# A change to a kernel

A Trainium2 kernel in Tile for eight cores. Each change is traced through the code before it is run; then its result is given, and at the end why.

## The inputs

From the reference program:

~~~python
kernel_name = 'mk_sandwich_d1_jaxref_r4_15874d'
~~~

The reference program's inputs, by name, type and shape, before any split over the cores:

~~~text
L0_attn_x: bfloat16 [4, 512, 1024]
L0_attn_w_qkv: bfloat16 [1536, 1024]
L0_attn_b_qkv: bfloat16 [1536]
L0_attn_w_o: bfloat16 [1024, 1024]
L0_attn_b_o: bfloat16 [1024]
L0_ffn_gate_w: bfloat16 [8, 1024]
L0_ffn_base_w: bfloat16 [1024, 1024]
L0_ffn_base_b: bfloat16 [1024]
L0_ffn_lora_A: bfloat16 [8, 16, 1024]
L0_ffn_lora_B: bfloat16 [8, 1024, 16]
~~~

## The kernel

This version passes the check below. Lines that stand in the diff are not repeated here, as marked.

~~~python
import math
from contextlib import ExitStack
import ml_dtypes
import numpy as np
# ... lines 5 to 11 stand in the diff
    get_dma_mask_from_physical,
    logical_to_physical_core_id,
)
BF = mybir.dt.bfloat16
F32 = mybir.dt.float32
ACT = mybir.ActivationFunctionType
ALU = mybir.AluOpType
AX = mybir.AxisListType
GROUPS = [list(range(8))]
EPS = 1e-5
def input_shard_spec():
    return {
        "L0_attn_x": (("core_a", "core_b"), None, None),
        "L0_attn_w_o": (("core_a", "core_b", "hbm"), None),
        "L0_ffn_base_w": (("core_a", "core_b", "hbm"), None),
        "L0_ffn_lora_A": (("core_a", "core_b", "hbm"), None, None),
        "L0_ffn_lora_B": (None, ("core_a", "core_b", "hbm"), None),
    }
def _consts():
    p = np.arange(128)
    t = np.arange(512)
    inv = 1.0 / 10000.0 ** (np.arange(0, 32, 2, dtype=np.float32) / 32)
    ang = t[None, :].astype(np.float32) * inv[(p % 32) // 2][:, None]
    cos = np.cos(ang)
    sin = np.sin(ang) * np.where(p % 2 == 0, -1.0, 1.0)[:, None]
# ... lines 37 to 53 stand in the diff
    x = ins["L0_attn_x"]
    w_qkv, b_qkv = ins["L0_attn_w_qkv"], ins["L0_attn_b_qkv"]
    w_o, b_o = ins["L0_attn_w_o"], ins["L0_attn_b_o"]
    gate_w = ins["L0_ffn_gate_w"]
# ... lines 58 to 89 stand in the diff
                out=wos[:, a, :, :].rearrange("p g (j d) -> p g j d", j=4),
                in_=wor[:, a * 512 : (a + 1) * 512].rearrange(
# ... lines 92 to 145 stand in the diff
                op0=ALU.subtract, op1=ALU.mult,
            )
            pt = ps.tile([128, 8, 128], BF, name="pt", tag="t")
            for kt in range(8):
# ... lines 150 to 261 stand in the diff
                        in1=ct[:, C_MASK + 512 - w : C_MASK + 512],
# ... lines 263 to 279 stand in the diff
                q0 = kt * 128
                w = 512 - q0
                for jp in range(2):
                    st = ps.tile([128, 2, 512], F32, name="st", tag="big")
# ... lines 284 to 317 stand in the diff
                taken, transfers = 0, []
                for half in range(2):
                    dst = logical_to_physical_core_id(
                        base + (rank & ~1) + half, arm.node_id_4, trn_type="TRN2"
                    )
                    free = get_dma_mask_from_physical(arm.pa.phys, dst) & ~taken
                    mine = [e for e in range(16) if free >> e & 1][:8]
                    mask = sum(1 << e for e in mine)
                    taken |= mask
                    pa = PhysicalAddress.from_phys(dst)
                    transfers.append(
# ... lines 329 to 380 stand in the diff
                )
            x2T = wk.tile([128, 8, 128], BF, name="x2T")
# ... lines 383 to 394 stand in the diff
            nc.vector.max(out=mx[:], in_=lg[:])
            ix = wk.tile([128, 8], mybir.dt.uint32, name="ix")
            nc.vector.max_index(out=ix[:], in_max=mx[:], in_values=lg[:])
            ixf = wk.tile([128, 2], F32, name="ixf")
            nc.vector.tensor_copy(out=ixf[:], in_=ix[:, 0:2])
            gsc = wk.tile([128, 4], F32, name="gsc")
            nc.vector.tensor_sub(out=gsc[:, 0:1], in0=mx[:, 1:2], in1=mx[:, 0:1])
            nc.scalar.activation(out=gsc[:, 1:2], in_=gsc[:, 0:1], func=ACT.Exp)
            nc.vector.tensor_scalar(
                out=gsc[:, 2:3], in0=gsc[:, 1:2], scalar1=0.5, scalar2=0.5,
                op0=ALU.mult, op1=ALU.add,
            )
            w12 = wk.tile([128, 2], F32, name="w12")
            nc.vector.reciprocal(out=w12[:, 0:1], in_=gsc[:, 2:3])
            nc.vector.tensor_mul(out=w12[:, 1:2], in0=w12[:, 0:1], in1=gsc[:, 1:2])
            wf = wk.tile([128, 2, 8], F32, name="wf")
            for i in range(2):
                nc.vector.tensor_scalar(
                    out=wf[:, i, :], in0=iota[:], scalar1=ixf[:, i : i + 1],
                    scalar2=w12[:, i : i + 1], op0=ALU.is_equal, op1=ALU.mult,
                )
            wf2 = wk.tile([128, 8], F32, name="wf2")
            nc.vector.tensor_add(out=wf2[:], in0=wf[:, 0, :], in1=wf[:, 1, :])
            hs = wk.tile([128, 8, 16], BF, name="hs")
            nc.vector.tensor_mul(
# ... lines 420 to 455 stand in the diff
~~~

## The check

Each version is built for the chip and then run in the instruction-level simulator with its race detector on. The run must end, and the outputs must be finite and agree with the reference within bounds. A version can fail by a data race, a semaphore race, a deadlock, NaN or inf, wrong values, a read of memory that it has not written, or a refusal by the build. The simulator fills memory that was never written with NaN and refuses most reads of bytes that still belong to an earlier tile. Tile gives a tile its slot at its first write; tiles of one tag take their slots in the order in which the code first writes them, while other ready work may be reordered; a deadlock over slots is found when the kernel is built.

## Change 1, to the kernel above

~~~diff
--- before.py
+++ after.py
@@ -5,7 +5,6 @@
 import concourse.bass as bass
 import concourse.tile as tile
 from concourse import mybir
-from concourse.kernels.custom_comms.mesh import tile_mesh_allgather_device
 from concourse.kernels.custom_comms.operand import DstId, remote_transfer
 from concourse.libnrt import (
     PhysicalAddress,
@@ -37,17 +36,20 @@
     perm = np.zeros((128, 128), np.float32)
     perm[p ^ 1, p] = 1.0
     ident = np.eye(128, dtype=np.float32)
+    keep = np.where(p[None, :] >= p[:, None], 3e38, 0.0)
     mask = np.zeros((128, 512), np.float32)
     mask[:, 384:] = np.where(p[None, :] > p[:, None], -1e30, 0.0)
     negsel = np.zeros((128, 128), np.float32)
     negsel[p % 32 == 0, :] = -1.0
-    ones = np.ones((128, 512), np.float32)
-    return np.concatenate([ident, perm, cos, sin, mask, negsel, ones], 1).astype(
-        ml_dtypes.bfloat16
-    )
-C_ID, C_PERM, C_COS, C_SIN, C_MASK, C_SEL, C_ONE, C_END = np.cumsum(
-    [0, 128, 128, 512, 512, 512, 128, 512]
+    blk = (p[:, None] // 32 == np.arange(4)[None, :]).astype(np.float32)
+    ones = np.ones((128, 128), np.float32)
+    first = np.concatenate([ident, perm, ones], 1)
+    second = np.concatenate([cos, sin, keep, keep, blk, negsel, mask], 1)
+    return np.concatenate([first, second], 1).astype(ml_dtypes.bfloat16)
+C_ID, C_PERM, C_ONE, C_COS, C_SIN, C_KEEP, C_BLK, C_SEL, C_MASK, C_END = np.cumsum(
+    [0, 128, 128, 128, 512, 512, 256, 4, 128, 512]
 ).tolist()
+SAFE = 29.0
 def kernel(tc, ins, outs):
     nc = tc.nc
     out = outs[0]
@@ -58,32 +60,90 @@
     base_w, base_b = ins["L0_ffn_base_w"], ins["L0_ffn_base_b"]
     lora_A, lora_B = ins["L0_ffn_lora_A"], ins["L0_ffn_lora_B"]
     scale = 1.0 / math.sqrt(32.0)
+    of = out.rearrange("b s d -> (b s) d")
     ctab = nc.inline_tensor(_consts(), name="ctab")
-    hh = nc.sync.partition_id() % 2
+    hs_sp = nc.sync.partition_id() % 2
+    hs_act = nc.scalar.partition_id() % 2
     with (
         tc.sbuf_pool(name="sb", bufs=1) as sb,
-        tc.sbuf_pool(name="wk", bufs=2) as wk,
         tc.psum_pool(name="ps", bufs=2) as ps,
-        ExitStack() as es,
         nc.allow_low_precision("bf16 intermediates"),
         nc.allow_non_contiguous_dma("small weights"),
+        ExitStack() as es,
+        ExitStack() as early,
     ):
-        ea = es.enter_context(tc.sbuf_pool(name="ea", bufs=1))
+        ea = early.enter_context(tc.sbuf_pool(name="ea", bufs=1))
+        wk = early.enter_context(tc.sbuf_pool(name="wk", bufs=2))
+        nc.scalar.preload_act_table_set("natural_log_exp_and_others")
         xs = ea.tile([128, 4, 1024], BF, name="xs")
+        ct = sb.tile([128, C_END], BF, name="ct")
+        wq = ea.tile([128, 6, 1024], BF, name="wq")
+        wor = ea.tile([128, 1024], BF, name="wor")
+        wbs = ea.tile([128, 1024], BF, name="wbs")
+        las = ea.tile([16, 1024], BF, name="las")
+        lbs = ea.tile([128, 8, 16], BF, name="lbs")
+        gws = ea.tile([8, 1024], BF, name="gws")
+        brq = ea.tile([1, 768], BF, name="brq")
+        brow = ea.tile([1, 512], BF, name="brow")
+        borow = sb.tile([1, 2, 1024], BF, name="borow")
+        xo = sb.tile([128, 2, 1024], BF, name="xo")
+        def load_x(t):
+            nc.sync.dma_start(out=xs[:, t, :], in_=x[0, t * 128 : (t + 1) * 128, :])
+        nc.scalar.dma_start(out=ct[:, 0:C_COS], in_=ctab[:, 0:C_COS])
         for t in range(4):
-            nc.sync.dma_start(out=xs[:, t, :], in_=x[0, t * 128 : (t + 1) * 128, :])
-        ct = sb.tile([128, C_END], BF, name="ct")
-        nc.scalar.dma_start(out=ct[:], in_=ctab[:, :])
+            load_x(t)
+        for i in range(2):
+            nc.scalar.dma_start(
+                out=wq[:, 4 + i, :],
+                in_=w_qkv[bass.ds(hs_act * 128 + 1024 + 256 * i, 128), :],
+            )
+        def load_q(g):
+            rows = w_qkv[bass.ds(hs_sp * 512, 512), :]
+            nc.sync.dma_start(
+                out=wq[:, g, :],
+                in_=rows.rearrange("(j g d) i -> g j d i", j=4, g=4)[g],
+            )
+        load_q(0)
+        nc.scalar.dma_start(out=ct[:, C_COS:], in_=ctab[:, C_COS:])
+        nc.scalar.dma_start(
+            out=brq[:, 0:512], in_=b_qkv[bass.ds(hs_act * 512, 512)].unsqueeze(0)
+        )
+        for i in range(2):
+            nc.scalar.dma_start(
+                out=brq[:, 512 + 128 * i : 640 + 128 * i],
+                in_=b_qkv[bass.ds(hs_act * 128 + 1024 + 256 * i, 128)].unsqueeze(0),
+            )
+        for g in range(1, 4):
+            load_q(g)
+        nc.sync.dma_start(out=wor[:], in_=w_o[:, :])
+        nc.sync.dma_start(out=wbs[:], in_=base_w[:, :])
+        nc.sync.dma_start(out=las[:], in_=lora_A[0, :, :])
+        nc.sync.dma_start(out=gws[:], in_=gate_w[:, :])
+        nc.sync.dma_start(out=lbs[:], in_=lora_B[:, :, :].rearrange("e o r -> o e r"))
+        nc.sync.dma_start(out=borow[:, 0, :], in_=b_o[:].unsqueeze(0))
+        nc.sync.dma_start(out=borow[:, 1, :], in_=base_b[:].unsqueeze(0))
+        for t in range(2):
+            nc.sync.dma_start(
+                out=xo[:, t, :], in_=x[0, bass.ds(hs_sp * 256 + t * 128, 128), :]
+            )
         ident = ct[:, C_ID : C_ID + 128]
-        wq = ea.tile([128, 6, 1024], BF, name="wq")
-        nc.sync.dma_start(out=wq[:, 4, :], in_=w_qkv[bass.ds(hh * 128 + 1024, 128), :])
-        nc.sync.dma_start(out=wq[:, 5, :], in_=w_qkv[bass.ds(hh * 128 + 1280, 128), :])
-        for j in range(4):
-            nc.sync.dma_start(
-                out=wq[:, j, :], in_=w_qkv[bass.ds(hh * 512 + j * 128, 128), :]
-            )
-        wor = ea.tile([128, 1024], BF, name="wor")
-        nc.scalar.dma_start(out=wor[:], in_=w_o[:, :])
+        one128 = ct[0:1, C_ONE : C_ONE + 128]
+        expo = sb.tile([128, 2], F32, name="expo")
+        nc.gpsimd.memset(expo[:, 0:1], -0.5)
+        nc.gpsimd.memset(expo[:, 1:2], -1.0)
+        mT = ea.tile([128, 4, 512], BF, name="mT")
+        nc.gpsimd.memset(mT[:], 0.0)
+        mpad = ea.tile([128, 4, 128], BF, name="mpad")
+        nc.gpsimd.memset(mpad[:], 0.0)
+        iota = sb.tile([128, 8], F32, name="iota")
+        nc.gpsimd.iota(
+            iota[:], pattern=[[1, 8]], base=0, channel_multiplier=0,
+            allow_small_or_imprecise_dtypes=True,
+        )
+        nc.gpsimd.tensor_copy(
+            out=brow[:].rearrange("p (g j d) -> p g j d", j=4, g=4),
+            in_=brq[:, 0:512].rearrange("p (j g d) -> p g j d", j=4, g=4),
+        )
         wos = ea.tile([128, 2, 4, 128], BF, name="wos")
         for a in range(2):
             nc.gpsimd.tensor_copy(
@@ -92,54 +152,40 @@
                     "p (j g d) -> p g j d", j=4, g=4
                 ),
             )
-        wbs = ea.tile([128, 1024], BF, name="wbs")
-        nc.scalar.dma_start(out=wbs[:], in_=base_w[:, :])
-        las = ea.tile([16, 1024], BF, name="las")
-        nc.scalar.dma_start(out=las[:], in_=lora_A[0, :, :])
-        lbs = ea.tile([128, 8, 16], BF, name="lbs")
-        nc.scalar.dma_start(out=lbs[:], in_=lora_B[:, :, :].rearrange("e o r -> o e r"))
-        gws = ea.tile([8, 1024], BF, name="gws")
-        nc.scalar.dma_start(out=gws[:], in_=gate_w[:, :])
-        brow = sb.tile([1, 768], BF, name="brow")
-        brq = sb.tile([1, 512], BF, name="brq")
-        nc.sync.dma_start(out=brq[:], in_=b_qkv[bass.ds(hh * 512, 512)].unsqueeze(0))
-        nc.gpsimd.tensor_copy(
-            out=brow[:, 0:512].rearrange("p (g j d) -> p g j d", j=4, g=4),
-            in_=brq[:].rearrange("p (j g d) -> p g j d", j=4, g=4),
-        )
-        nc.sync.dma_start(
-            out=brow[:, 512:640], in_=b_qkv[bass.ds(hh * 128 + 1024, 128)].unsqueeze(0)
-        )
-        nc.sync.dma_start(
-            out=brow[:, 640:768], in_=b_qkv[bass.ds(hh * 128 + 1280, 128)].unsqueeze(0)
-        )
-        borow = sb.tile([1, 2, 1024], BF, name="borow")
-        nc.scalar.dma_start(out=borow[:, 0, :], in_=b_o[:].unsqueeze(0))
-        nc.scalar.dma_start(out=borow[:, 1, :], in_=base_b[:].unsqueeze(0))
-        xo = sb.tile([128, 2, 1024], BF, name="xo")
-        for t in range(2):
-            nc.sync.dma_start(
-                out=xo[:, t, :], in_=x[0, bass.ds(hh * 256 + t * 128, 128), :]
-            )
-        mhalf = sb.tile([128, 4], F32, name="mhalf")
-        nc.gpsimd.memset(mhalf[:], -0.5)
+        pack_o = ea.tile([128, 1024], BF, name="pack_o")
+        pack_f = ea.tile([128, 1280], BF, name="pack_f")
+        ag_o = sb.tile([128, 8, 1024], BF, name="ag_o")
+        ag_f = sb.tile([128, 8, 1280], BF, name="ag_f")
+        xa = [sb.tile([128, 2, 256], BF, name=f"xa{g}") for g in range(4)]
+        gath = [sb.tile([128, 7, 1024], BF, name=f"gath{t}") for t in range(2)]
+        cc = es.enter_context(
+            tc.collective(
+                replica_groups=GROUPS,
+                shared_outs=[ag_o[:], ag_f[:]]
+                + [a[:] for a in xa]
+                + [a[:] for a in gath],
+                sems=8,
+            )
+        )
+        s_ago, s_agf = cc.sems[0:2]
+        s_xa, s_out = cc.sems[2:6], cc.sems[6:8]
         def mm(o, l, r, start=True, stop=True):
             nc.tensor.matmul(o, l, r, start=start, stop=stop, skip_group_check=True)
-        def ln_stats(src, name, t):
+        def ln_stats(halves, name):
             st = wk.tile([128, 2, 6], F32, name="st_" + name)
-            nc.vector.bn_stats(out=st[:, 0, :], in_=src[:, 0:512])
-            nc.vector.bn_stats(out=st[:, 1, :], in_=src[:, 512:1024])
+            for i, h in enumerate(halves):
+                nc.vector.bn_stats(out=st[:, i, :], in_=h)
             mv = wk.tile([128, 2], F32, name="mv_" + name)
             nc.vector.bn_aggr(out=mv[:], in_=st[:].rearrange("p a b -> p (a b)"))
             rs = wk.tile([128, 2], F32, name="rs_" + name)
             nc.gpsimd.tensor_scalar_add(rs[:, 0:1], mv[:, 1:2], EPS)
             nc.gpsimd.tensor_tensor(
-                out=rs[:, 1:2], in0=rs[:, 0:1], in1=mhalf[:, 0:1], op=ALU.pow
+                out=rs[:, 1:2], in0=rs[:, 0:1], in1=expo[:, 0:1], op=ALU.pow
             )
             return mv[:, 0:1], rs[:, 1:2]
         xT = ea.tile([128, 8, 512], BF, name="xT")
         for t in range(4):
-            mean, rstd = ln_stats(xs[:, t, :], "ln1", t)
+            mean, rstd = ln_stats([xs[:, t, 0:512], xs[:, t, 512:1024]], "ln1")
             xl = wk.tile([128, 1024], BF, name="xl")
             nc.vector.tensor_scalar(
                 out=xl[:], in0=xs[:, t, :], scalar1=mean, scalar2=rstd,
@@ -150,112 +196,77 @@
                 nc.tensor.transpose(
                     pt[:, kt, :], xl[:, kt * 128 : (kt + 1) * 128], ident
                 )
-            nc.vector.tensor_copy(out=xT[:, :, t * 128 : (t + 1) * 128], in_=pt[:])
-        wqT = ea.tile([128, 4, 8, 4, 32], BF, name="wqT")
-        wkT = ea.tile([128, 2, 8, 128], BF, name="wkT")
-        for rt in (4, 5, 0, 1, 2, 3):
+            if t % 2:
+                nc.scalar.copy(out=xT[:, :, t * 128 : (t + 1) * 128], in_=pt[:])
+            else:
+                nc.vector.tensor_copy(out=xT[:, :, t * 128 : (t + 1) * 128], in_=pt[:])
+        wqT = [ea.tile([128, 8, 128], BF, name=f"wqT{i}") for i in range(6)]
+        def turn(src, dst, eng):
             pt = ps.tile([128, 8, 128], BF, name="pt", tag="t")
             for kt in range(8):
-                nc.tensor.transpose(
-                    pt[:, kt, :], wq[:, rt, kt * 128 : (kt + 1) * 128], ident
-                )
-            if rt >= 4:
-                nc.scalar.copy(out=wkT[:, rt - 4, :, :], in_=pt[:])
+                nc.tensor.transpose(pt[:, kt, :], src(kt), ident)
+            if eng == "act":
+                nc.scalar.copy(out=dst, in_=pt[:])
             else:
-                nc.scalar.copy(
-                    out=wqT[:, :, :, rt, :],
-                    in_=pt[:].rearrange("p k (g d) -> p g k d", g=4),
-                )
-        pack_o = sb.tile([128, 1024], BF, name="pack_o")
-        pack_f = sb.tile([128, 1280], BF, name="pack_f")
-        pt = ps.tile([128, 8, 128], BF, name="pt", tag="t")
-        for a in range(2):
-            for g in range(4):
-                nc.tensor.transpose(pt[:, a * 4 + g, :], wos[:, a, g, :], ident)
-        nc.scalar.copy(out=pack_o[:], in_=pt[:].rearrange("p a b -> p (a b)"))
-        pt = ps.tile([128, 8, 128], BF, name="pt", tag="t")
-        for kt in range(8):
-            nc.tensor.transpose(pt[:, kt, :], wbs[:, kt * 128 : (kt + 1) * 128], ident)
-        nc.scalar.copy(out=pack_f[:, 0:1024], in_=pt[:].rearrange("p a b -> p (a b)"))
-        pt = ps.tile([128, 8, 128], BF, name="pt", tag="t")
-        for kt in range(8):
-            nc.tensor.transpose(
-                pt[:, 0, kt * 16 : (kt + 1) * 16],
-                las[:, kt * 128 : (kt + 1) * 128], ident[0:16, 0:16],
-            )
-            nc.tensor.transpose(
-                pt[:, 2, kt * 8 : (kt + 1) * 8],
-                gws[:, kt * 128 : (kt + 1) * 128], ident[0:8, 0:8],
-            )
-        nc.tensor.transpose(
-            pt[:, 1, :], lbs[:].rearrange("p e r -> p (e r)"), ident
-        )
-        nc.scalar.copy(
-            out=pack_f[:, 1024:1280], in_=pt[:, 0:2, :].rearrange("p a b -> p (a b)")
-        )
-        gT = sb.tile([128, 8, 8], BF, name="gT")
-        nc.scalar.copy(out=gT[:].rearrange("p a b -> p (a b)"), in_=pt[:, 2, 0:64])
-        ag_o = sb.tile([128, 8, 1024], BF, name="ag_o")
-        ag_f = sb.tile([128, 8, 1280], BF, name="ag_f")
-        tile_mesh_allgather_device(
-            tc, ag_o[:], pack_o[:], "R p f -> S p R f", replica_groups=GROUPS
-        )
-        tile_mesh_allgather_device(
-            tc, ag_f[:], pack_f[:], "R p f -> S p R f", replica_groups=GROUPS
-        )
-        pb = ps.tile([128, 5], F32, name="pb", tag="t")
+                nc.vector.tensor_copy(out=dst, in_=pt[:])
+        def turn_q(i, eng):
+            turn(lambda kt: wq[:, i, kt * 128 : (kt + 1) * 128], wqT[i][:], eng)
+        for i in (4, 0, 5):
+            turn_q(i, "act")
+        pb = ps.tile([128, 5], F32, name="pb", tag="o")
         one1 = ct[0:1, C_ONE : C_ONE + 1]
         for g in range(4):
             mm(pb[:, g : g + 1], brow[:, g * 128 : (g + 1) * 128], one1)
-        mm(pb[:, 4:5], brow[:, 512:640], one1)
+        mm(pb[:, 4:5], brq[:, 512:640], one1)
         bcol = sb.tile([128, 5], F32, name="bcol")
         nc.vector.tensor_copy(out=bcol[:], in_=pb[:])
-        qk = sb.tile([128, 5, 512], BF, name="qk")
+        qk = [ea.tile([128, 512], BF, name=f"qk{g}") for g in range(5)]
+        sq = [ea.tile([128, 512], BF, name=f"sq{g}") for g in range(5)]
         cosT, sinT = ct[:, C_COS : C_COS + 512], ct[:, C_SIN : C_SIN + 512]
-        for g in (4, 0, 1, 2, 3):
-            pq = ps.tile([128, 512], F32, name="pq", tag="o")
+        def project(g, eng):
+            pq = ps.tile([128, 512], F32, name="pq", tag="t")
             for kt in range(8):
-                if g == 4:
-                    l = wkT[:, 0, kt, :]
-                else:
-                    l = wqT[:, g, kt, :, :].rearrange("p j d -> p (j d)")
-                mm(pq[:], l, xT[:, kt, :], kt == 0, kt == 7)
+                mm(pq[:], wqT[g][:, kt, :], xT[:, kt, :], kt == 0, kt == 7)
             qb = wk.tile([128, 512], BF, name="qb")
-            nc.scalar.activation(
-                out=qb[:], in_=pq[:], func=ACT.Identity, bias=bcol[:, g : g + 1]
-            )
+            if eng == "act":
+                nc.scalar.activation(
+                    out=qb[:], in_=pq[:], func=ACT.Identity, bias=bcol[:, g : g + 1]
+                )
+            else:
+                nc.vector.tensor_scalar(
+                    out=qb[:], in0=pq[:], scalar1=bcol[:, g : g + 1], scalar2=None,
+                    op0=ALU.add,
+                )
             pr = ps.tile([128, 512], F32, name="pr", tag="t")
             mm(pr[:], ct[:, C_PERM : C_PERM + 128], qb[:])
+            nc.gpsimd.tensor_mul(out=sq[g][:], in0=qb[:], in1=qb[:])
             t1 = wk.tile([128, 512], BF, name="t1")
             nc.vector.tensor_mul(out=t1[:], in0=qb[:], in1=cosT)
             t2 = wk.tile([128, 512], BF, name="t2")
             nc.vector.tensor_mul(out=t2[:], in0=pr[:], in1=sinT)
-            nc.vector.tensor_add(out=qk[:, g, :], in0=t1[:], in1=t2[:])
-        vs = sb.tile([128, 4, 128], BF, name="vs")
+            nc.vector.tensor_add(out=qk[g][:], in0=t1[:], in1=t2[:])
+        project(4, "act")
+        project(0, "act")
+        vs = ea.tile([128, 4, 128], BF, name="vs")
         pv = ps.tile([128, 4, 128], F32, name="pv", tag="o")
         for t in range(4):
+            mm(pv[:, t, :], one128, brq[:, 640:768], True, False)
             for kt in range(8):
                 mm(
-                    pv[:, t, :], xT[:, kt, t * 128 : (t + 1) * 128], wkT[:, 1, kt, :],
-                    kt == 0, False,
-                )
-            mm(pv[:, t, :], ct[0:1, C_ONE : C_ONE + 128], brow[:, 640:768], False, True)
-        nc.scalar.copy(out=vs[:], in_=pv[:])
-        aT = sb.tile([128, 2, 4, 256], BF, name="aT")
-        mpads = []
-        for i in range(2):
-            mp = sb.tile([128, 4, 128], BF, name=f"mpad{i}")
-            nc.gpsimd.memset(mp[:], 0.0)
-            mpads.append(mp)
-        kT = qk[:, 4, :]
-        for g in range(4):
+                    pv[:, t, :], xT[:, kt, t * 128 : (t + 1) * 128], wqT[5][:, kt, :],
+                    False, kt == 7,
+                )
+        nc.vector.tensor_copy(out=vs[:], in_=pv[:])
+        kT = qk[4]
+        aT = [ea.tile([128, 2, 256], BF, name=f"aT{g}") for g in range(4)]
+        def row_max(g):
             m32 = wk.tile([128, 4, 4], F32, name="m32")
             for qt in range(4):
                 w = (qt + 1) * 128
                 for j in range(4):
                     js = slice(32 * j, 32 * j + 32)
                     s = ps.tile([128, 512], F32, name="s", tag="t")
-                    mm(s[:, 0:w], qk[js, g, qt * 128 : w], kT[js, 0:w])
+                    mm(s[:, 0:w], qk[g][js, qt * 128 : w], kT[js, 0:w])
                     junk = wk.tile([128, 512], BF, name="junk")
                     nc.vector.tensor_tensor_reduce(
                         out=junk[:, 0:w], in0=s[:, 0:w],
@@ -263,17 +274,17 @@
                         scale=1.0, scalar=-3e38, op0=ALU.add, op1=ALU.max,
                         accum_out=m32[:, qt, j : j + 1],
                     )
-            mp = mpads[g % 2]
             nc.gpsimd.tensor_copy(
-                out=mp[:].rearrange("p q (j r) -> p q j r", j=4)[:, :, :, 0], in_=m32[:]
+                out=mpad[:].rearrange("p q (j r) -> p q j r", j=4)[:, :, :, 0],
+                in_=m32[:],
             )
             pm = ps.tile([128, 512], BF, name="pm", tag="t")
             for qt in range(4):
                 nc.tensor.transpose(
-                    pm[:, qt * 128 : (qt + 1) * 128], mp[:, qt, :], ident
-                )
-            mT = wk.tile([128, 512], BF, name="mT")
-            nc.vector.tensor_copy(out=mT[:], in_=pm[:])
+                    pm[:, qt * 128 : (qt + 1) * 128], mpad[:, qt, :], ident
+                )
+            nc.vector.tensor_copy(out=mT[:, g, :], in_=pm[:])
+        def attend(g, use_max):
             po = ps.tile([128, 512], F32, name="po", tag="o")
             pz = ps.tile([128, 512], F32, name="pz", tag="o")
             for kt in range(4):
@@ -284,34 +295,116 @@
                     for jj in range(2):
                         j = jp * 2 + jj
                         js = slice(32 * j, 32 * j + 32)
-                        mm(st[:, jj, 0:w], kT[js, q0 : q0 + 128], qk[js, g, q0:512], True, False)
-                        mm(st[:, jj, 0:w], ct[js, C_SEL : C_SEL + 128], mT[js, q0:512], False, True)
+                        mm(
+                            st[:, jj, 0:w], kT[js, q0 : q0 + 128], qk[g][js, q0:512],
+                            True, not use_max,
+                        )
+                        if use_max:
+                            mm(
+                                st[:, jj, 0:w], ct[js, C_SEL : C_SEL + 128],
+                                mT[js, g, q0:512], False, True,
+                            )
                     pT = wk.tile([128, 2, 512], BF, name="pT", bufs=6)
                     nc.scalar.activation(
                         out=pT[:, :, 0:w], in_=st[:, :, 0:w], func=ACT.Exp, scale=scale
                     )
-                    nc.gpsimd.affine_select(
-                        out=pT[:, :, 0:128], in_=pT[:, :, 0:128],
-                        pattern=[[0, 2], [1, 128]], compare_op=ALU.is_ge, fill=0.0,
-                        base=0, channel_multiplier=-1,
+                    nc.vector.tensor_tensor(
+                        out=pT[:, :, 0:128], in0=pT[:, :, 0:128],
+                        in1=ct[:, C_KEEP : C_KEEP + 256].rearrange(
+                            "p (a b) -> p a b", a=2
+                        ),
+                        op=ALU.min,
                     )
                     for jj in range(2):
                         j = jp * 2 + jj
                         js = slice(32 * j, 32 * j + 32)
                         mm(po[js, q0:512], vs[:, kt, js], pT[:, jj, 0:w], kt == 0, kt == 3)
-                        mm(pz[js, q0:512], ct[:, C_ONE : C_ONE + 32], pT[:, jj, 0:w], kt == 0, kt == 3)
-            lz = wk.tile([128, 512], F32, name="lz")
-            nc.scalar.activation(out=lz[:], in_=pz[:], func=ACT.Ln)
-            rz = wk.tile([128, 512], F32, name="rz")
-            nc.scalar.activation(out=rz[:], in_=lz[:], func=ACT.Exp, scale=-1.0)
+                        mm(
+                            pz[js, q0:512], ct[:, C_ONE : C_ONE + 32], pT[:, jj, 0:w],
+                            kt == 0, kt == 3,
+                        )
+            zs = wk.tile([128, 512], F32, name="zs", bufs=1)
+            nc.vector.tensor_copy(out=zs[:], in_=pz[:])
+            rz = wk.tile([128, 512], F32, name="rz", bufs=1)
+            nc.gpsimd.tensor_tensor(
+                out=rz[:], in0=zs[:], in1=expo[:, 1:2].to_broadcast([128, 512]),
+                op=ALU.pow,
+            )
             nc.vector.tensor_mul(
-                out=aT[:, :, g, :],
-                in0=po[:].rearrange("p (h t) -> p h t", h=2),
-                in1=rz[:].rearrange("p (h t) -> p h t", h=2),
-            )
-        xa = sb.tile([128, 2, 4, 256], BF, name="xa")
-        with tc.collective(replica_groups=GROUPS, shared_outs=[xa[:]], sems=1, stream="pair") as cc:
-            (recv,) = cc.sems
+                out=aT[g][:].rearrange("p h t -> p (h t)"), in0=po[:], in1=rz[:]
+            )
+        turn(
+            lambda i: wos[:, i // 4, i % 4, :],
+            pack_o[:].rearrange("p (a b) -> p a b", a=8), "dve",
+        )
+        cc.remote_dma_broadcast_einops(
+            ag_o[:], pack_o[:], remote_sem=s_ago, repeat="R p f -> S p R f"
+        )
+        turn(
+            lambda kt: wbs[:, kt * 128 : (kt + 1) * 128],
+            pack_f[:, 0:1024].rearrange("p (a b) -> p a b", a=8), "dve",
+        )
+        pt = ps.tile([128, 8, 128], BF, name="pt", tag="t")
+        for kt in range(8):
+            nc.tensor.transpose(
+                pt[:, 0, kt * 16 : (kt + 1) * 16],
+                las[:, kt * 128 : (kt + 1) * 128], ident[0:16, 0:16],
+            )
+            nc.tensor.transpose(
+                pt[:, 2, kt * 8 : (kt + 1) * 8],
+                gws[:, kt * 128 : (kt + 1) * 128], ident[0:8, 0:8],
+            )
+        nc.tensor.transpose(pt[:, 1, :], lbs[:].rearrange("p e r -> p (e r)"), ident)
+        nc.vector.tensor_copy(
+            out=pack_f[:, 1024:1280], in_=pt[:, 0:2, :].rearrange("p a b -> p (a b)")
+        )
+        gT = sb.tile([128, 8, 8], BF, name="gT")
+        nc.vector.tensor_copy(
+            out=gT[:].rearrange("p a b -> p (a b)"), in_=pt[:, 2, 0:64]
+        )
+        cc.remote_dma_broadcast_einops(
+            ag_f[:], pack_f[:], remote_sem=s_agf, repeat="R p f -> S p R f"
+        )
+        cc.wait_inc(s_ago, 16, acquire=[ag_o[:]])
+        cc.wait_inc(s_agf, 16, acquire=[ag_f[:]])
+        attend(0, False)
+        for g in range(1, 4):
+            turn_q(g, "dve")
+            project(g, "dve")
+        pn = ps.tile([128, 5, 4, 4], F32, name="pn", tag="t")
+        for g in range(5):
+            for t in range(4):
+                mm(
+                    pn[:, g, t, :], sq[g][:, t * 128 : (t + 1) * 128],
+                    ct[:, C_BLK : C_BLK + 4],
+                )
+        n2 = sb.tile([128, 2], BF, name="n2")
+        nc.vector.tensor_reduce(
+            out=n2[:, 0:1], in_=pn[:, 0:4, :, :].rearrange("p a b c -> p (a b c)"),
+            axis=AX.X, op=ALU.max,
+        )
+        nc.vector.tensor_reduce(
+            out=n2[:, 1:2], in_=pn[:, 4, :, :].rearrange("p b c -> p (b c)"),
+            axis=AX.X, op=ALU.max,
+        )
+        pn2 = ps.tile([1, 2, 128], BF, name="pn2", tag="t")
+        for i in range(2):
+            nc.tensor.transpose(pn2[:, i, :], n2[:, i : i + 1], ident)
+        nm = sb.tile([1, 2], F32, name="nm")
+        nc.vector.tensor_reduce(out=nm[:], in_=pn2[:], axis=AX.X, op=ALU.max)
+        bound = sb.tile([1, 1], F32, name="bound")
+        nc.vector.tensor_mul(out=bound[:], in0=nm[:, 0:1], in1=nm[:, 1:2])
+        flag = sb.tile([1, 1], mybir.dt.int32, name="flag")
+        nc.vector.tensor_scalar(
+            out=flag[:], in0=bound[:], scalar1=(SAFE / scale) ** 2, scalar2=None,
+            op0=ALU.is_gt,
+        )
+        unsafe = nc.values_load(flag[:], min_val=0, max_val=1)
+        with tc.If(unsafe > 0):
+            for g in range(4):
+                row_max(g)
+            attend(0, True)
+        def exchange(g):
             for arm in tc.SwitchCoreId([mybir.EngineType.Pool], n=128):
                 rank = arm.logical % 8
                 base = arm.logical - rank
@@ -329,52 +422,49 @@
                         remote_transfer(
                             dst_ids=[DstId(rid=pa.rid, pnc=pa.pnc)],
                             dma_engine_mask=mask,
-                            remote_sem=recv.sem,
-                            src=aT[:, half, :, :].rearrange("p a b -> p (a b)"),
-                            dst=xa[:, rank & 1, :, :].rearrange("p a b -> p (a b)"),
+                            remote_sem=s_xa[g].sem,
+                            src=aT[g][:, half, :],
+                            dst=xa[g][:, rank & 1, :],
                         )
                     )
                 cc.remote_dma_fused(transfers)
-            cc.wait_inc(recv, 16, acquire=[xa[:]])
-        ob = sb.tile([128, 2, 1024], BF, name="ob")
-        iota = sb.tile([128, 8], F32, name="iota")
-        nc.gpsimd.iota(
-            iota[:], pattern=[[1, 8]], base=0, channel_multiplier=0,
-            allow_small_or_imprecise_dtypes=True,
-        )
-        one128 = ct[0:1, C_ONE : C_ONE + 128]
-        for t in range(2):
-            ts = slice(t * 128, (t + 1) * 128)
-            py = ps.tile([128, 1024], F32, name="py", tag="big")
+            cc.wait_inc(s_xa[g], 16, acquire=[xa[g][:]])
+        def halves(tag):
+            if tag == "t":
+                return [ps.tile([128, 512], F32, name=f"ph{n}", tag="t")[:] for n in range(2)]
+            b = ps.tile([128, 2, 512], F32, name="pbig", tag="big")
+            return [b[:, n, :] for n in range(2)]
+        def wo_bias(py):
+            for n in range(2):
+                mm(py[n], one128, borow[:, 0, n * 512 : (n + 1) * 512], True, False)
+        def wo_part(py, t, g):
             for n in range(2):
                 for a in range(2):
-                    for g in range(4):
-                        kt = a * 4 + g
-                        mm(
-                            py[:, n * 512 : (n + 1) * 512].rearrange("p (r o) -> p r o", r=4),
-                            xa[:, a, g, ts],
-                            ag_o[:, 4 * n : 4 * n + 4, kt * 128 : (kt + 1) * 128],
-                            kt == 0, False,
-                        )
-                mm(
-                    py[:, n * 512 : (n + 1) * 512], one128,
-                    borow[:, 0, n * 512 : (n + 1) * 512], False, True,
-                )
-            mean, rstd = ln_stats(py, "lny", t)
-            yn = wk.tile([128, 1024], F32, name="yn")
-            nc.vector.tensor_scalar(
-                out=yn[:], in0=py[:], scalar1=mean, scalar2=rstd,
-                op0=ALU.subtract, op1=ALU.mult,
-            )
+                    kt = a * 4 + g
+                    mm(
+                        py[n].rearrange("p (r o) -> p r o", r=4),
+                        xa[g][:, a, t * 128 : (t + 1) * 128],
+                        ag_o[:, 4 * n : 4 * n + 4, kt * 128 : (kt + 1) * 128],
+                        False, g == 3 and a == 1,
+                    )
+        def post(py, t):
+            mean1, rstd1 = ln_stats(py, "lny")
             x1 = wk.tile([128, 1024], F32, name="x1")
-            nc.vector.tensor_add(out=x1[:], in0=yn[:], in1=xo[:, t, :])
-            mean, rstd = ln_stats(x1, "ln2", t)
+            for n in range(2):
+                ns = slice(n * 512, (n + 1) * 512)
+                nc.vector.scalar_tensor_tensor(
+                    out=x1[:, ns], in0=py[n], scalar=rstd1, in1=xo[:, t, ns],
+                    op0=ALU.mult, op1=ALU.add,
+                )
+            sh = wk.tile([128, 3], F32, name="sh")
+            nc.gpsimd.tensor_mul(out=sh[:, 0:1], in0=mean1, in1=rstd1)
+            mean, rstd = ln_stats([x1[:, 0:512], x1[:, 512:1024]], "ln2")
             xl2 = wk.tile([128, 1024], BF, name="xl2")
             nc.vector.tensor_scalar(
                 out=xl2[:], in0=x1[:], scalar1=mean, scalar2=rstd,
                 op0=ALU.subtract, op1=ALU.mult,
             )
-            pt = ps.tile([128, 8, 128], BF, name="pt", tag="t")
+            pt = ps.tile([128, 8, 128], BF, name="pt", tag="o")
             for kt in range(8):
                 nc.tensor.transpose(
                     pt[:, kt, :], xl2[:, kt * 128 : (kt + 1) * 128], ident
@@ -383,12 +473,12 @@
             nc.scalar.copy(out=x2T[:], in_=pt[:])
             pl = ps.tile([128, 136], F32, name="pl", tag="o")
             for kt in range(8):
+                mm(pl[:, 128:136], x2T[:, kt, :], gT[:, kt, :], kt == 0, kt == 7)
+            for kt in range(8):
                 mm(
                     pl[:, 0:128].rearrange("p (e r) -> p e r", e=8), x2T[:, kt, :],
                     ag_f[:, :, 1024 + kt * 16 : 1024 + kt * 16 + 16], kt == 0, kt == 7,
                 )
-            for kt in range(8):
-                mm(pl[:, 128:136], x2T[:, kt, :], gT[:, kt, :], kt == 0, kt == 7)
             lg = wk.tile([128, 8], F32, name="lg")
             nc.vector.tensor_copy(out=lg[:], in_=pl[:, 128:136])
             mx = wk.tile([128, 8], F32, name="mx")
@@ -420,36 +510,97 @@
                 out=hs[:], in0=pl[:, 0:128].rearrange("p (e r) -> p e r", e=8),
                 in1=wf2[:].unsqueeze(2).to_broadcast([128, 8, 16]),
             )
-            ph = ps.tile([128, 128], BF, name="ph", tag="t")
+            pf = halves("big")
+            for n in range(2):
+                ns = slice(n * 512, (n + 1) * 512)
+                rs = slice(4 * n, 4 * n + 4)
+                o3 = pf[n].rearrange("p (r o) -> p r o", r=4)
+                mm(pf[n], one128, borow[:, 1, ns], True, False)
+                for kt in range(8):
+                    mm(o3, x2T[:, kt, :], ag_f[:, rs, kt * 128 : (kt + 1) * 128], False, False)
+            ph = ps.tile([128, 128], BF, name="ph", tag="o")
             nc.tensor.transpose(ph[:], hs[:].rearrange("p e r -> p (e r)"), ident)
             hT = wk.tile([128, 128], BF, name="hT")
             nc.scalar.copy(out=hT[:], in_=ph[:])
-            pf = ps.tile([128, 1024], F32, name="pf", tag="big")
+            for n in range(2):
+                mm(
+                    pf[n].rearrange("p (r o) -> p r o", r=4), hT[:],
+                    ag_f[:, 4 * n : 4 * n + 4, 1152:1280], False, True,
+                )
+            mean2, rstd2 = ln_stats(pf, "lnf")
+            nc.gpsimd.tensor_mul(out=sh[:, 1:2], in0=mean2, in1=rstd2)
+            nc.gpsimd.tensor_scalar(
+                out=sh[:, 2:3], in0=sh[:, 1:2], scalar1=sh[:, 0:1], scalar2=-1.0,
+                op0=ALU.add, op1=ALU.mult,
+            )
+            ob = wk.tile([128, 1024], BF, name="ob")
+            on = wk.tile([128, 1024], F32, name="on")
             for n in range(2):
                 ns = slice(n * 512, (n + 1) * 512)
-                o3 = pf[:, ns].rearrange("p (r o) -> p r o", r=4)
-                rs = slice(4 * n, 4 * n + 4)
-                for kt in range(8):
-                    mm(o3, x2T[:, kt, :], ag_f[:, rs, kt * 128 : (kt + 1) * 128], kt == 0, False)
-                mm(pf[:, ns], one128, borow[:, 1, ns], False, False)
-                mm(o3, hT[:], ag_f[:, rs, 1152:1280], False, True)
-            mean, rstd = ln_stats(pf, "lnf", t)
-            fn = wk.tile([128, 1024], F32, name="fn")
-            nc.vector.tensor_scalar(
-                out=fn[:], in0=pf[:], scalar1=mean, scalar2=rstd,
-                op0=ALU.subtract, op1=ALU.mult,
-            )
-            nc.vector.tensor_add(out=ob[:, t, :], in0=fn[:], in1=x1[:])
-        es.close()
-        late = es.enter_context(tc.sbuf_pool(name="late", bufs=1))
-        gath = late.tile([128, 8, 2048], BF, name="gath")
-        tile_mesh_allgather_device(
-            tc, gath[:], ob[:].rearrange("p a b -> p (a b)"), "R p f -> S p R f",
-            replica_groups=GROUPS,
-        )
-        of = out.rearrange("b s d -> (b s) d")
-        for r in range(8):
-            nc.sync.dma_start(
-                out=of[r * 256 : (r + 1) * 256, :].rearrange("(t p) d -> p t d", p=128),
-                in_=gath[:, r, :].rearrange("p (t d) -> p t d", t=2),
-            )
+                nc.vector.scalar_tensor_tensor(
+                    out=on[:, ns], in0=pf[n], scalar=rstd2, in1=x1[:, ns],
+                    op0=ALU.mult, op1=ALU.add,
+                )
+                nc.scalar.activation(
+                    out=ob[:, ns], in_=on[:, ns], func=ACT.Identity, bias=sh[:, 2:3]
+                )
+            for arm in tc.SwitchCoreId(
+                [mybir.EngineType.Pool, mybir.EngineType.SP], n=128
+            ):
+                rank = arm.logical % 8
+                if rank:
+                    dst = logical_to_physical_core_id(
+                        arm.logical - rank, arm.node_id_4, trn_type="TRN2"
+                    )
+                    pa = PhysicalAddress.from_phys(dst)
+                    cc.remote_dma_fused(
+                        [
+                            remote_transfer(
+                                dst_ids=[DstId(rid=pa.rid, pnc=pa.pnc)],
+                                dma_engine_mask=get_dma_mask_from_physical(
+                                    arm.pa.phys, dst
+                                ),
+                                remote_sem=s_out[t].sem,
+                                src=ob[:],
+                                dst=gath[t][:, rank - 1, :],
+                            )
+                        ]
+                    )
+                else:
+                    senders = (
+                        logical_to_physical_core_id(
+                            arm.logical + r, arm.node_id_4, trn_type="TRN2"
+                        )
+                        for r in range(1, 8)
+                    )
+                    cc.wait_inc(
+                        s_out[t],
+                        sum(
+                            bin(get_dma_mask_from_physical(p, arm.pa.phys)).count("1")
+                            for p in senders
+                        ),
+                        acquire=[gath[t][:]],
+                    )
+                    nc.sync.dma_start(out=of[t * 128 : (t + 1) * 128, :], in_=ob[:])
+                    nc.sync.dma_start(
+                        out=of[256:, :].rearrange("(r t p) d -> t p r d", r=7, t=2)[t],
+                        in_=gath[t][:],
+                    )
+        exchange(0)
+        py0 = halves("t")
+        wo_bias(py0)
+        for g in range(1, 4):
+            attend(g, True)
+            exchange(g)
+            wo_part(py0, 0, g - 1)
+        wo_part(py0, 0, 3)
+        py1 = halves("big")
+        wo_bias(py1)
+        for g in range(4):
+            wo_part(py1, 1, g)
+        early.close()
+        wk = late = es.enter_context(
+            tc.sbuf_pool(name="late", bufs=2, reuse_waits="tile")
+        )
+        post(py0, 0)
+        post(py1, 1)
~~~

### Trace

1. The hunks in order.
   - The import of `tile_mesh_allgather_device` goes.
   - `_consts` gains `keep` and `blk` and is reordered.
   - Loads are re-queued, q weights load per group, and pools split into `ea`/`wk` under `early`.
   - One `tc.collective` with eight semaphores covers `ag_o`, `ag_f`, four `xa` and two `gath`.
   - Layer-norm takes halves. `turn`, `project`, `row_max` and `attend` become functions over PSUM tags "t", "o" and "big".
   - A norm bound feeds `tc.If(unsafe > 0)`. `exchange(g)` runs per group.
   - `wo_part` accumulates per group, `post` folds the means, and the output goes only to rank 0.

2. Constant columns. The cumulative sums are ID 0, PERM 128, ONE 256, COS 384, SIN 896, KEEP 1408, BLK 1664, SEL 1668, MASK 1796, END 2308. `second` is cos, sin, keep, keep, blk, negsel, mask: 512+512+128+128+4+128+512 = 1924, and 384+1924 = 2308. The names match the data, and both DMAs together write every column.

3. Does `load_q` keep the head order? For g = 0, `"(j g d) i -> g j d i"` gives rows j·128+d, landing on partitions j·32+d. The old code transposed block j and placed its g slice at `wqT[:, :, :, rt, :]`, also column j·32+d. `brow` uses the same (g j d) order, and `brq[:, 512:768]` keeps the k and v biases. The three `brq` DMAs cover 0..767.

4. Mask. `keep` is 3e38 where query ≥ key and 0 elsewhere, in two copies for jj. `ALU.min` on an exponential, which is non-negative, yields 0 above the diagonal and the value itself below. 3e38 fits bf16. Both inputs are SBUF tiles starting at partition 0, so the different-quadrant hazard of the Trainium skill's VectorE page does not arise.

5. Who writes `mT` when `unsafe` is 0? `nc.gpsimd.memset(mT[:], 0.0)` covers all four groups, so `attend(1, True)` adds `negsel` times zero. In the unsafe case `row_max` fills all g and `attend(0, True)` rewrites `aT[0]` before `exchange(0)`. `mpad` is zeroed and only column r = 0 of each 32 is rewritten.

6. Is the bound sound? `sq[g]` is the square of the unrotated `qb`. Rotation preserves pair norms, so `blk` sums are head norms. `pn` holds 5·16 = 80 fp32 columns, each written by a single matmul, so a later start clears no unfinished sum. The first reduce reads 64 columns, the second 16. The scaled score stays within about 29 when the flag is 0; exp(29) is near 4e12, and 512 such terms are finite.

7. PSUM slots. "t" is 2 slots of one bank, "o" is 2 of one bank, "big" is 2 of two banks: 8 banks in all. `halves("t")` takes both "t" slots for `py0` from `wo_bias(py0)` until `post(py0, 0)`. Does anything in between need "t"? `attend` uses `po`/`pz` on "o" and `st` on "big"; `exchange` uses none; `row_max` and `turn` precede. Then `py1` takes one "big" slot, and `pf` of `post(py0, 0)` the other. `pf` of the second post comes after `py1` is read by the two `scalar_tensor_tensor` calls. In `post`, `pt`, `pl`, `ph` rotate over two "o" slots, with `pt` consumed by `x2T` before `ph`. No slot cycle.

8. Accumulation. `pv` per t: bias with start True, then kt = 0..7 without it. t = 1 starts after t = 0 is complete, so clearing bits is harmless, as the PSUM page of the Trainium skill describes. `py0`: bias starts each bank, then g = 0..3 accumulate and stop at g = 3, a = 1; each half has its own bank. `pf` is alike, with `hT` last. In `pl` the gate group ends before the LoRA group starts.

9. Algebra of `post`. `x1 = py·rstd1 + xo` omits −mean1·rstd1, a per-row constant that the next layer-norm removes. The final bias is −(mean2·rstd2 + mean1·rstd1), computed in `sh[:, 2:3]`, which restores both.

10. Operands. GpSimd reads `zs`, `rz`, `expo`, `qb`, `mv`: all SBUF. `zs` is copied out of PSUM by VectorE first. VectorE's `scalar_tensor_tensor` has one PSUM tensor, and the other is SBUF. bf16 PSUM tiles are written by transposes only.

11. Space. `sb` is about 82 KiB: `gath` 28672, `ag_f` 20480, `ag_o` 16384, `ct` 4616, and `borow`, `xo`, `xa` at 4096 each. `ea` is 79104 bytes and early `wk` about 29 KiB. The total is near 190 KiB against roughly 208 usable, and the late pool replaces the early ones.

12. Semaphores. Each `s_xa[g]` receives 8 engines from each of two pair members, 16, matching `wait_inc(s_xa[g], 16`. Every core sends before it waits, so Pool cannot lock against its partner. For `s_out[t]`, rank 0 sums the engine counts of the same masks that the senders use, per t, on separate semaphores. `s_ago` and `s_agf` expect 16; how `remote_dma_broadcast_einops` splits engines is not printed, but eight senders with two engines each fits. `pack_f` needs only PE and VectorE before its send, so the Pool wait after it cannot hold that send back.

13. Does `early.close()` hand `aT` or `pack_o` bytes to `late` while a send still reads them? The sends are issued through `cc`, and Tile derives releases from all accessors; `reuse_waits="tile"` names per-tile waits. `gath` and `xa` live in `sb`, never reused, so a fast sender cannot write over another tile. The internals are not printed; the lines show no unordered reuse.

14. Output. Rank 0 writes rows t·128.. from `ob`, and rows 256.. from `gath[t]`, slot rank−1 matching `"(r t p) d -> t p r d"`. The t = 0 and t = 1 stores are disjoint. Other ranks write no `out`. Whether the check reads their copies is not printed; this is a residual risk.

15. Weighing. No certain fault stands. The riskiest new access is the late pool's reuse of the send sources, closed by Tile's releases over accessors. Next is the output on rank 0 only, whose gather is fully counted by `s_out[t]`. The forecast is a pass.

Verdict before the run: it passes the check (chance of passing: 70 in 100).

### Result

The version passed the check.

## Why change 1 passed

A near version deadlocked:

~~~text
concourse.bass_interp.DeadlockException: Deadlock detected!
 Core 0 deadlocked waiting for Sem107 (collective_6_88), sem=80 is_ge 112 in instruction I-6787
 Core 0 deadlocked waiting for Sem97 (barrier_Pool_Activation_PE_DVE_SP_release), sem=0 is_ge 1 in instruction I-5566
~~~

From that version to this one:

~~~diff
--- before.py
+++ after.py
@@ -568,5 +568,18 @@
                     )
                 else:
-                    cc.wait_inc(s_out[t], 16 * 7, acquire=[gath[t][:]])
+                    senders = (
+                        logical_to_physical_core_id(
+                            arm.logical + r, arm.node_id_4, trn_type="TRN2"
+                        )
+                        for r in range(1, 8)
+                    )
+                    cc.wait_inc(
+                        s_out[t],
+                        sum(
+                            bin(get_dma_mask_from_physical(p, arm.pa.phys)).count("1")
+                            for p in senders
+                        ),
+                        acquire=[gath[t][:]],
+                    )
                     nc.sync.dma_start(out=of[t * 128 : (t + 1) * 128, :], in_=ob[:])
                     nc.sync.dma_start(
~~~

The easiest place to break is rank 0's count on `s_out[t]`. Each of the seven other ranks sends `ob` with `dma_engine_mask=get_dma_mask_from_physical(arm.pa.phys, dst)`. The rank 0 arm announces the sum of `bin(get_dma_mask_from_physical(p, arm.pa.phys)).count("1")` over those seven senders, with sender and receiver in the same argument order. The announced total is therefore the one the senders' masks deliver.

The near version announced `16 * 7` = 112 instead. Its run stopped with core 0 waiting on collective_6_88 at `sem=80 is_ge 112`: the masks together gave 80, so at least one sender uses fewer than 16 engines (the per-sender split is not printed). Index 6 of the collective is likely `s_out[0]`, since `s_xa, s_out = cc.sems[2:6], cc.sems[6:8]`. The stuck instruction is likely the SP store that reads `gath[t][:]`, because `wait_inc` itself executes nothing here: its acquire dependents wait, and besides them, in this kernel, only the end of the kernel does. The barrier line, sem=0, likely follows from that stall.

The deciding rule, that an announced count must not exceed what the senders' masks add, comes from the code and the message.

On a chip. No chip run of this version is shown, and a pass in the simulator leaves that open.

The trace in hindsight. The forecast was right. Step 12 decided it, by matching the announced sum on `s_out[t]` to the senders' masks. Its guess of two engines per sender agrees with the settled count: each of eight senders adds 2, so 16.

Step 12 is false in "the Pool wait after it": `cc.wait_inc` executes nothing here, and later users of `ag_o` and `ag_f` wait. Step 10 is false in "GpSimd reads `zs`, `rz`": GpSimd writes `rz`, and VectorE reads it. Step 4's "0 above the diagonal" holds only with queries as rows: in the stored tile `pT`, with keys on the partitions, the zeros lie below the diagonal.

Step 13 rested on unprinted internals of the pools and the collective. The pass settles, for the simulator only, its reuse doubt and step 14's doubt about the other ranks' `out`.

To carry over. When a gather's senders use engine masks that depend on the core pair, check that the receiver's announced count is summed from those same masks, sender and receiver in the same order, and is not a fixed 16 per sender.
